# A change to a kernel

A Trainium2 kernel in raw Bass. Each change is traced through the code before it is run; then its result is given, and at the end why.

## The inputs

From the reference program:

~~~python
kernel_name = 'mk_vit_tower_cls_d1_tok_img768_r4_7d6f1a'
~~~

The reference program's inputs, by name, type and shape:

~~~text
x: float32 [16, 3, 96, 96]
cls_tok: float32 [1, 1, 192]
L0_tok_ln_gamma: float32 [3840]
L0_tok_ln_beta: float32 [3840]
L0_tok_W: float32 [3840, 192]
L0_tok_b: float32 [192]
L0_attn_w_q: float32 [192, 192]
L0_attn_b_q: float32 [192]
L0_attn_w_k: float32 [192, 192]
L0_attn_b_k: float32 [192]
L0_attn_w_v: float32 [192, 192]
L0_attn_b_v: float32 [192]
L0_attn_w_o: float32 [192, 192]
L0_attn_b_o: float32 [192]
L0_attn_bias_table: float32 [257, 12]
L0_ffn_router_w: float32 [192, 8]
L0_ffn_w_gate: float32 [8, 192, 192]
L0_ffn_w_up: float32 [8, 192, 192]
L0_ffn_w_down: float32 [8, 192, 192]
L0_ffn_ws_gate: float32 [192, 768]
L0_ffn_ws_up: float32 [192, 768]
L0_ffn_ws_down: float32 [768, 192]
L0_ffn_sg_w: float32 [192, 1]
L0_ffn_sg_b: float32 [1]
~~~

## The kernel

This version passes the check below. Parts that the changes do not touch are left out, as marked.

~~~python
from contextlib import ExitStack
import concourse.bass as bass
from concourse import mybir
F32 = mybir.dt.float32
F16 = mybir.dt.float16
ALU = mybir.AluOpType
ACT = mybir.ActivationFunctionType
AX = mybir.AxisListType
P = 128
IMAGES, POSITIONS, D = 16, 37, 192
N = IMAGES * POSITIONS
HALF = N // 2
TILES = 5
NPAD = TILES * P
REST = N - 4 * P
PATCH_DIM = 16 * 16 * 15
EPS = 1e-5
INNER, RING, RK = 6, 2, 96
CHUNKS = INNER + RING
SHIFTS = 5
HEADS, HD = 12, 16
GROUPS, LANES = 3, 4
BLOCK = GROUPS * POSITIONS
QROWS = 64 + POSITIONS
PAIRS = IMAGES // 2
HV = HD + 1
VW = GROUPS * HV
# ... lines 28 to 30 left out
QC, KC, VC, OC, RC = 0, 384, 768, 960, 1152
AW = RC + 9
QA, KA, QB, KB, VP = 0, 128, 256, 384, 512
RP = VP + RC - VC
PW = RP + 9
CROWS = 97
EXPERTS, HID, SHARED = 8, 192, 768
FT = (SHARED + EXPERTS * HID) // P
ST = SHARED // P
PIECES = 3
PT_ = FT // PIECES
SX, SW, SPIX, SPW, SK, SH, QKS = 64.0, 64.0, 16.0, 256.0, 16.0, 16.0, 64.0
# ... lines 43 to 46 left out
ABUF = 3
CONSTS = 128 + 2 * CHUNKS + 1 + D + GROUPS + EXPERTS
FRONT = 3 * P
# ... lines 50 to 57 left out
    half, r = divmod(f, 4)
# ... lines 59 to 61 left out
def vit_kernel(nc, x_inner, x_ring, w_inner, w_ring, gb, consts, j_rev, ind, tok_b, cls, tab,
               aw_a, aw_b, aw_c, f_a, f_b, f_d, gate_rows, out):
    with ExitStack() as ctx:
        def sb(name, shape, dt=F32):
            return ctx.enter_context(nc.sbuf_tensor(name, shape, dt))
        def sem(name):
            return ctx.enter_context(nc.semaphore(name))
        PS = ctx.enter_context(nc.psum_tensor("PS", [P, 8, 512], F32))
# ... lines 70 to 74 left out
        xsq = sb("xsq", [P, 9 * N])
        xsqv = xsq[:, 0:CHUNKS * NPAD].rearrange("p (c n) -> p c n", c=CHUNKS)
# ... lines 77 to 80 left out
        kscale = cst[:, 136:137]
        bmask = cst[:, 137:329]
        bones = cst[:, 329:332]
        cst_rank = cst[:, 332:340]
# ... lines 85 to 91 stand in the diff
        one = sb("one", [P, 1])
        oneh = sb("oneh", [P, 1], F16)
        xhl = sb("xhl", [P, CHUNKS * NPAD])
        xhlv = xhl[:, :].bitcast(F16).rearrange("p (k c n) -> p k c n", k=2, c=CHUNKS)
# ... lines 96 to 99 left out
        WHC = CHUNKS * (D + 1) // 2
        wh = whl[:, 0:WHC].bitcast(F16).rearrange("p (c d) -> p c d", c=CHUNKS)
# ... lines 102 to 108 left out
        small = sb("small", [P, 48, TILES])
        t1 = sb("t1", [P, TILES, D])
        h1 = sb("h1", [P, TILES, D])
        h2 = sb("h2", [P, TILES, D])
        hn = sb("hn", [P, TILES, 256])
# ... lines 114 to 118 left out
        XO = sb("XO", [CROWS, P], F16)
        CA, CC = wef[:, 0:NPAD], wef[0:CROWS, NPAD:2 * NPAD]
        awst = sb("awst", [P, 3, AW])
        WAh, WAl, WB = (sb(n, [P, PW], F16) for n in ("WAh", "WAl", "WB"))
        WC = sb("WC", [CROWS, PW], F16)
# ... lines 124 to 137 left out
        PT = xhl[0:BLOCK, 0:PAIRS * LANES * QROWS].rearrange("p (b r q) -> p b r q", b=PAIRS, r=LANES)
        rden = sb("rden", [QROWS, PAIRS // 2, 2 * LANES, GROUPS])
        cn = xs[0:QROWS, 0:PAIRS * 256].rearrange("p (b d) -> p b d", b=PAIRS)
        PC = PT_ * P
# ... lines 142 to 152 left out
        Gb = xs[:, 0:EXPERTS * N].rearrange("p (e n) -> p e n", e=EXPERTS)
        g8 = whl[:, 0:480].rearrange("p (k t e) -> p k t e", k=12, t=TILES)
        lg = whl[:, 480:525].rearrange("p (t e) -> p t e", t=TILES)
        Gf = whl[:, 525:565].rearrange("p (t e) -> p t e", t=TILES)
        GT = sb("GT", [EXPERTS, NPAD])
        work = vhl[:, 0:7 * HALF].rearrange("p (k n) -> p k n", k=7)
        silu, sgate, hf = work[:, 0:2], work[:, 2:4], work[:, 4:7]
# ... lines 160 to 167 stand in the diff
        d_w = [sem(f"d_w{i}") for i in range(4)]
        d_gb, d_cst, d_rows, d_tab = sem("d_gb"), sem("d_cst"), sem("d_rows"), sem("d_tab")
        d_aw = [sem(f"d_aw{k}") for k in range(3)]
# ... lines 171 to 175 left out
        names = """p_sq p_mn p_st p_bw p_cp p_cc p_main p_bias p_t p_k p_q p_v p_s p_pt p_av p_ct p_wo p_r p_gt p_gu p_dn p_end
                   a_first a_xh a_xsq a_s0 a_bw a_sqr a_cs a_aw a_wh a_sqrt a_hi a_k a_q a_v a_exp a_pth a_chi a_dup a_sig a_gt
# ... lines 178 to 181 left out
        S = {n: sem(n) for n in names}
        def bank(b, rows=P):
# ... lines 184 to 186 left out
        def yparts(cols, rows=P):
# ... lines 188 to 192 left out
        def values_tokens(t):
            t0 = t // 3 * HALF + t % 3 * VTILE
            return slice(t0, t0 + (VTILE, VTILE, HALF - VFULL)[t % 3])
        def values_bank(t):
            tok = values_tokens(t)
            c0 = D * (t in (1, 4))
            return PS[0:tok.stop - tok.start, (7, 7, 0, 1, 1, 2)[t], c0:c0 + D]
        def patch_out(t):
            c0 = D * (0, 1, 0, 0, 1)[t]
            return PS[:, (3, 3, 4, 5, 5)[t], c0:c0 + D]
        def bias_out(t):
            c0 = D * (t % 2)
            return PS[:, (6, 6, 7, 7, 0)[t], c0:c0 + D]
# ... lines 206 to 216 stand in the diff
            return w.rearrange("p (q c) -> p q c", q=2)
        def pair_cols(C, p, rows):
            c0 = 2 * p * POSITIONS
            return C[0:rows, c0:c0 + 2 * POSITIONS].rearrange("p (b q) -> p b q", b=2)
        def context_bank(i):
            return (6, 4, 5, 7)[i]
        def pair_queries(b, pr, k, rows):
            c0 = (2 * pr + k) * QROWS
            return PS[0:rows, b, c0:c0 + 2 * 64].rearrange("p (b q) -> p b q", b=2)[:, :, 0:POSITIONS]
        block = ctx.enter_context(nc.Block())
        @block.sync
        def _(sp):
            def load_pixels(i):
                rows, src = (P, x_inner[:, 2 * i:2 * i + 2, :]) if i < 3 else (RK, x_ring)
                sp.dma_start(xsv[0:rows, 2 * i:2 * i + 2, :], src).then_inc(d_x[i], 16)
            def load_weights(i):
# ... lines 233 to 235 left out
                else:
                    sp.dma_start(wring[0:RK, :, :], w_ring).then_inc(d_w[i], 16)
            sp.dma_start(gbs[:, :, :], gb).then_inc(d_gb, 16)
# ... lines 239 to 241 left out
            sp.wait_ge(S["v_aw0"], 1)
            sp.dma_start(awst[:, 0, :], aw_a).then_inc(d_aw[0], 16)
            sp.dma_start(awst[:, 1, :], aw_b).then_inc(d_aw[1], 16)
# ... lines 245 to 256 stand in the diff
                             vsrc[:, 3 * h:3 * h + 2].rearrange("p t g r c -> p t (g r c)")).then_inc(d_vw[h], 16)
                sp.wait_ge(S["a_v"], 3 * h + 3)
                sp.dma_start(v_rows[h * HALF + VFULL:(h + 1) * HALF, :],
                             vsrc[0:HALF - VFULL, 3 * h + 2].rearrange("p g r c -> p (g r c)")).then_inc(d_vw[h], 16)
            def values_in(h):
                sp.wait_ge(d_vw[h], 32)
                if h == 0:
                    sp.wait_ge(S["g_vz"], 1)
                src = v_rows[h * HALF:(h + 1) * HALF, :].rearrange("(b k) (g c) -> k b g c", k=POSITIONS, g=GROUPS)
# ... lines 266 to 269 left out
            for p in range(PIECES):
                if p == 0:
                    for k in range(3):
                        sp.wait_ge(d_aw[k], (16, 16, 48)[k])
                if p == 1:
# ... lines 275 to 277 left out
                    sp.wait_ge(S["p_av"], PAIRS)
                    sp.wait_ge(S["a_fw"], 6)
                    sp.wait_ge(S["v_fw"], 6)
                cols = slice(p * PC, (p + 1) * PC)
                sa, sbb, sd = stages(p)
                sp.dma_start(sa, f_a[:, :, cols]).then_inc(d_f[p], 16)
                sp.dma_start(sbb, f_b[:, :, cols]).then_inc(d_f[p], 16)
                sp.dma_start(sd, f_d[:, p * PT_:(p + 1) * PT_, :]).then_inc(d_f[p], 16)
            sp.wait_ge(S["a_gt"], 2)
            sp.dma_start(gate_rows[:, :], GT[:, 0:N]).then_inc(d_gt, 16)
            sp.wait_ge(d_gt, 16)
            for e in range(EXPERTS):
                sp.dma_start(Gb[:, e, :], gate_rows[e:e + 1, :].to_broadcast([P, N])).then_inc(d_g[e], 16)
            for t0, t1_ in ((0, 2), (2, 4)):
                sp.wait_ge(S["v_fin"], t1_)
                sp.dma_start(out[t0 * P:t1_ * P, :].rearrange("(t p) d -> p t d", p=P),
                             fin[:, t0:t1_, 0:D]).then_inc(d_out, 16)
            sp.wait_ge(S["v_fin"], TILES)
            sp.dma_start(out[4 * P:N, :], fin[0:REST, 4, 0:D]).then_inc(d_out, 16)
            sp.wait_ge(d_out, 48)
        @block.tensor
        def _(pe):
            mm = nc.tensor.matmul
            def beta_rows(i):
# ... lines 302 to 308 left out
                for n, (j, K, w) in enumerate(parts, 10 * i):
                    q = 32 * (n % 4)
                    last = mm(PS[q:q + 32, 2, 0:D], gbflat[0:K, j + 1:j + 33], w, start=(n < 4), stop=(n >= 28))
                if i == 3:
                    last.then_inc(S["p_bw"], 1)
            def square_rows(i):
                if i == 0:
                    pe.wait_ge(S["v_one"], 1)
                pe.wait_ge(S["a_xsq"], 2 * i + 2)
                K = P if i < 3 else RK
# ... lines 319 to 326 stand in the diff
                if i == 0:
                    pe.wait_ge(S["a_cs"], 1)
                pe.wait_ge(S["a_xh"], i + 1)
                pe.wait_ge(S["v_xl"], i + 1)
                K = P if i < 3 else RK
# ... lines 332 to 341 stand in the diff
                K = P if i < 3 else RK
                for j in (2 * i, 2 * i + 1):
                    for n, w in enumerate((wh, wl)):
                        q = 64 * (j % 2) + 32 * n
                        last = mm(PS[q:q + 32, 2, D:2 * D], oneh[0:K, :].to_broadcast([K, 32]), w[0:K, j, 0:D],
                                  start=False, stop=(i == 3), skip_group_check=True)
                if i == 3:
                    last.then_inc(S["p_cp"], 1)
# ... lines 350 to 358 left out
            def patch(j, t):
                K = P if j < INNER else RK
                tok = slice(t * P, (t + 1) * P)
                mm(patch_out(t), xh[0:K, j, tok], wh[0:K, j, 0:D], start=(j == 0 and t in (0, 2, 3)), stop=False,
                   skip_group_check=True)
                mm(patch_out(t), xl[0:K, j, tok], wh[0:K, j, 0:D], start=False, stop=False, skip_group_check=True)
                return mm(patch_out(t), xh[0:K, j, tok], wl[0:K, j, :], start=False, stop=(j == CHUNKS - 1),
                          skip_group_check=True)
            def patches(i):
                weights_ready(i)
                column_sums(i)
                for j in (2 * i, 2 * i + 1):
                    for t in range(TILES):
                        patch(j, t)
# ... lines 373 to 382 stand in the diff
                mm(PS[:, 0, 0:D], one[:, :].to_broadcast([P, P]), csparts[:, :], start=True,
                   stop=True).then_inc(S["p_cc"], 1)
            pe.wait_ge(S["v_one"], 1)
# ... lines 386 to 388 left out
            square_rows(0)
# ... lines 390 to 392 left out
            square_rows(1)
            mean_rows(1)
            beta_rows(2)
# ... lines 396 to 425 stand in the diff
            def transposes(n, banks, tiles):
                for t in tiles:
                    pe.wait_ge(S["v_hn"], TILES * n + t + 1)
                    oa = PS[:, banks[0], t * P:(t + 1) * P] if t < 3 else PS[:, banks[2], (t - 3) * P:(t - 2) * P]
                    ob = PS[:, banks[1], t * P:(t + 1) * P] if t < 3 else PS[:, banks[2], (t - 1) * P:t * P]
                    nc.tensor.transpose(oa, hn[:, t, 0:P], ident)
                    pe.wait_ge(S["a_dup"], TILES * n + t + 1)
                    nc.tensor.transpose(ob, hn[:, t, P:2 * P], ident).then_inc(S["p_t"], 1)
# ... lines 434 to 437 left out
                    pe.wait_ge(S["a_hi"], 4 * n + 2 * half + (1 if k == 0 else 2))
                if k in (3, 4):
                    pe.wait_ge(S["v_lo"], 4 * n + 2 * half + (1 if k == 3 else 2))
# ... lines 441 to 447 stand in the diff
                    tokens_ready(0, half, i)
                last = mm(PS[:, kq_bank(f), 0:HALF], wparts(c0, c0 + P)[i],
                          xparts(slice(half * HALF, (half + 1) * HALF))[i], start=(i == 0), stop=(i == 4))
                if i == 4:
                    last.then_inc(S["p_q" if q else "p_k"], 1)
# ... lines 453 to 457 left out
            def kq_second(f):
                if f >= 6:
                    pe.wait_ge(S["a_v"], f - 4)
# ... lines 461 to 466 stand in the diff
                    pe.wait_ge(S["v_lo"], 4)
                if i == 3:
                    pe.wait_ge(S["a_k"], 2)
                if i == 5:
                    pe.wait_ge(S["v_kb"], 2)
                for k, (w, x) in enumerate(zip(wparts(VP, VP + D), xparts(values_tokens(i)))):
                    last = mm(values_bank(i), x, w, start=(k == 0 and i not in (1, 4)), stop=(k == 4),
                              skip_group_check=True)
                last.then_inc(S["p_v"], 1)
            def scores(u):
# ... lines 477 to 481 left out
                for pair in range(2):
                    for bi in (0, 1):
                        b = 2 * (2 * u + pair) + bi
                        tok = slice(b * POSITIONS, (b + 1) * POSITIONS)
                        for g in range(GROUPS):
                            for r in range(LANES):
                                rows = slice(32 * r, 32 * r + 32)
                                col = pair * BLOCK + g * POSITIONS
                                last = mm(PS[64 * bi:64 * bi + POSITIONS, 3 + r, col:col + POSITIONS],
                                          Q32[rows, g // 2, tok], K32[rows, g, tok], start=False, stop=True,
                                          skip_group_check=True)
                last.then_inc(S["p_s"], 1)
            def pt(p):
# ... lines 495 to 500 left out
                for r in range(LANES):
                    last = nc.tensor.transpose(PS[0:BLOCK, (7, 0)[p % 2], r * QROWS:(r + 1) * QROWS],
                                               prob[:, u % 2, r, pair * BLOCK:(pair + 1) * BLOCK],
                                               ident[0:QROWS, 0:QROWS])
                last.then_inc(S["p_pt"], 1)
            def av(p):
# ... lines 507 to 512 left out
                for r in range(LANES):
                    for bi in (0, 1):
                        q0, q1 = (0, 64) if bi == 0 else (64, QROWS)
                        c0 = (p % 2) * LANES * VW + r * VW
                        last = mm(PS[q0:q1, 1 + p // 2 % 2, c0:c0 + VW], PT[:, p, r, q0:q1],
                                  vv[:, 2 * p + bi, :, r * HV:(r + 1) * HV],
                                  start=(p % 2 == 0 and r == 0), stop=True, skip_group_check=True)
                last.then_inc(S["p_av"], 1)
            def ct(p):
# ... lines 522 to 528 left out
                c0 = (p % 2) * 2 * QROWS
# ... lines 530 to 532 left out
            def wo(t):
# ... lines 534 to 537 left out
                tok = slice(t * P, (t + 1) * P)
                mm(attention_out(t), CA[:, tok], awst[:, 0, OC:OC + D], start=(t in (0, 2, 3)), stop=False,
                   skip_group_check=True)
                last = mm(attention_out(t), CC[:, tok], awst[0:CROWS, 2, OC:OC + D], start=False, stop=True,
                          skip_group_check=True)
                last.then_inc(S["p_wo"], 1)
            def keys_ready(half):
# ... lines 545 to 555 stand in the diff
            scores(1)
            kq_second(7)
            for t in (3, 4, 5):
                values(t)
# ... lines 560 to 586 left out
            def router():
# ... lines 588 to 590 left out
                for t in range(TILES):
                    tok = slice(t * P, (t + 1) * P)
                    for k, (x, w) in enumerate(zip(yparts(tok, CROWS), wparts(RP, RP + 9))):
                        mm(PS[:, 7, 9 * t:9 * t + 9], x, w, start=(t == 0 and k == 0), stop=False,
                           skip_group_check=True)
                    last = mm(PS[:, 7, 9 * t:9 * t + 9], XO[:, :], WC[:, RP:RP + 9], start=False, stop=True,
                              skip_group_check=True)
                last.then_inc(S["p_r"], 1)
            def gu(i, passes=STEADY):
# ... lines 600 to 603 left out
                if i == 1 and passes[0][0] == 0:
                    pe.wait_ge(S["v_h"], 2 * TILES)
                if i >= 2 and passes[0][0] == 0:
                    pe.wait_ge(S["v_hf"], i - 1)
                cols = slice(half * HALF, (half + 1) * HALF)
# ... lines 609 to 612 left out
                for k, m in passes:
                    if f == 0 and m == 0:
                        tokens_ready(1, half, k)
                    last = mm(PS[:, 3 + 2 * (i % 2) + m, 0:HALF], w5[m][k], x5[k], start=(k == 0), stop=(k == 4))
                if passes[-1][0] == 4:
                    last.then_inc(S["p_gu"], 1)
            def gates(k):
# ... lines 620 to 623 left out
                for t in (range(4) if k == 0 else (4,)):
                    last = nc.tensor.transpose(PS[0:EXPERTS, 7, t % 4 * P:(t % 4 + 1) * P], Gf[:, t, :], ident)
                last.then_inc(S["p_gt"], 1)
            def down(f):
# ... lines 628 to 632 left out
                if f == 0:
                    pe.wait_ge(S["v_pad"], 2)
                if f == ST:
                    pe.wait_ge(S["v_acc"], TILES)
                Dh, Dl = split(f // PT_)[3:]
                for t in range(TILES):
                    tok = slice(t * P, (t + 1) * P)
                    o = PS[:, t // 2, D * (t % 2):D * (t % 2) + D]
                    for k, (a, w) in enumerate(((ah, Dh), (al, Dh), (ah, Dl))):
                        last = mm(o, a[:, f % ABUF, tok], w[:, f % PT_, :], start=(f in (0, ST) and t % 2 == 0 and k == 0),
                                  stop=(f in (ST - 1, FT - 1) and k == 2), skip_group_check=True)
                    if f == FT - 1 and t in (1, 3):
                        last.then_inc(S["p_end"], 1)
                last.then_inc(S["p_dn"] if f < FT - 1 else S["p_end"], 1)
# ... lines 647 to 663 left out
        def _(act):
            A = nc.scalar.activation
            def squares(i):
                act.wait_ge(d_x[i], 16)
                K = P if i < 3 else RK
                for j in (2 * i, 2 * i + 1):
                    A(xsqv[0:K, j, 0:N], xsv[0:K, j, :], ACT.Square,
                      scale=cntroot[0:K, j:j + 1]).then_inc(S["a_xsq"], 1)
            def pixels(i):
                act.wait_ge(d_x[i], 16)
                K = P if i < 3 else RK
                A(xh[0:K, 2 * i:2 * i + 2, 0:N], xsv[0:K, 2 * i:2 * i + 2, :], ACT.Copy,
                  scale=SPIX).then_inc(S["a_xh"], 1)
            nc.scalar.dma_start(cst[:, :], consts).then_inc(d_cst, 16)
            act.wait_ge(S["g_tab"], 1)
            for r0 in (0, 64):
                nc.scalar.dma_start(tabs[r0:r0 + 36, :, :], tab[0:36]).then_inc(d_tab, 16)
                nc.scalar.dma_start(tabs[r0 + 36:r0 + 37, :, :], tab[36:37]).then_inc(d_tab, 16)
# ... lines 682 to 688 stand in the diff
            def first_shift(i):
                act.wait_ge(d_w[i], 16)
                for j in (2 * i, 2 * i + 1):
                    A(we[:, j, :], slabv[:, 0, j, :], ACT.Identity, scale=gbs[:, 0, j:j + 1]).then_inc(S["a_s0"], 1)
            def weights_high(i):
                K = P if i < 3 else RK
                if i < 3:
                    act.wait_ge(S["v_fold"], 2 * (SHIFTS - 1) * (i + 1))
                else:
                    act.wait_ge(S["v_ring"], RING)
                A(wh[0:K, 2 * i:2 * i + 2, 0:D], we[0:K, 2 * i:2 * i + 2, :], ACT.Copy, scale=SPW).then_inc(S["a_wh"], 1)
            first_shift(0)
            pixels(0)
            squares(0)
            weights_high(0)
            first_shift(1)
            pixels(1)
            squares(1)
            weights_high(1)
# ... lines 708 to 744 stand in the diff
                Ah, _, Bw, Dh, _ = split(p)
                k, m = divmod(q, 2)
                W, st = (Ah, Bw, Dh)[k], stages(p)[k]
                part = slice(3 * m, 3 * m + 3) if k == 2 else slice(m, m + 1)
                A(W[:, part], st[:, part], ACT.Copy, scale=SW).then_inc(S["a_fw"], 1)
            def root(k):
                row, tiles, ready = NORMS[k]
                act.wait_ge(S["v_stat"], ready)
                A(small[:, row + 1, tiles[0]:tiles[-1] + 1], small[:, row, tiles[0]:tiles[-1] + 1],
                  ACT.Sqrt).then_inc(S["a_sqrt"], 1)
            def high_parts(n, banks, part):
                a, b = ((PS[:, banks[0], 0:FRONT], PS[:, banks[1], 0:FRONT]) if part == 0 else
                        (PS[:, banks[2], 0:2 * P], PS[:, banks[2], 2 * P:4 * P]))
                cols = slice(0, FRONT) if part == 0 else slice(FRONT, NPAD)
                act.wait_ge(S["p_t"], TILES * n + (3, 5)[part])
                if n == 1 and part == 0:
                    act.wait_ge(S["p_v"], VTILES)
                A(XAh[:, cols], a, ACT.Copy, scale=SX).then_inc(S["a_hi"], 1)
                A(XB[:, cols], b, ACT.Copy, scale=SX).then_inc(S["a_hi"], 1)
            def copies(n, tiles):
                for t in tiles:
                    act.wait_ge(S["v_hn"], TILES * n + t + 1)
                    A(hn[:, t, D:256], hn[:, t, P:D], ACT.Copy).then_inc(S["a_dup"], 1)
            def kq_high(f):
                q, g, half = kq_product(f)
                cols = slice(half * HALF, (half + 1) * HALF)
# ... lines 771 to 773 left out
                if q:
                    A(Q32[:, g, cols], PS[:, kq_bank(f), 0:HALF], ACT.Copy, scale=QKS / XW).then_inc(S["a_q"], 1)
                else:
                    A(K32[:, 0, cols], PS[:, kq_bank(f), 0:HALF], ACT.Copy, scale=keven[:, :])
                    A(K32[:, 1, cols], PS[:, kq_bank(f), 0:HALF], ACT.Copy, scale=kodd[:, :]).then_inc(S["a_k"], 1)
            def values_copy(t):
                act.wait_ge(S["p_v"], (2, 2, 3, 5, 5, 6)[t])
                if t == 0:
                    act.wait_ge(S["g_v1"], 1)
                o = values_bank(t)
# ... lines 784 to 795 stand in the diff
            A(small[:, 46, 0:1], one[:, :], ACT.Exp)
            copies(0, (3, 4))
            ffn_high(0, 0)
# ... lines 799 to 808 left out
            def exps(u):
# ... lines 810 to 812 left out
                A(prob[:, u % 2], sdif[:, u % 2], ACT.Exp, scale=1.0 / (4 * QKS)).then_inc(S["a_exp"], 1)
# ... lines 814 to 822 left out
            def ctx_high(i):
                act.wait_ge(S["p_ct"], 2 * i + 2)
                for k, (C, rows) in enumerate(((CA, P), (CC, CROWS))):
                    for pr in (0, 1):
                        last = A(pair_cols(C, 2 * i + pr, rows), pair_queries(context_bank(i), pr, k, rows), ACT.Copy)
                last.then_inc(S["a_chi"], 2)
            def weights_copy(p):
                act.wait_ge(S["p_pt"], p + 1)
                A(PT[:, p].rearrange("p r q -> p (r q)"), PS[0:BLOCK, (7, 0)[p % 2], 0:LANES * QROWS],
                  ACT.Copy).then_inc(S["a_pth"], 1)
# ... lines 833 to 850 left out
            def alpha_tanh():
                act.wait_ge(S["v_lg"], 1)
                A(small[:, 31, :], lg[:, :, 8], ACT.Tanh, scale=0.5).then_inc(S["a_sig"], 1)
            def gate_tanh():
                act.wait_ge(S["v_dif"], 1)
                A(small[:, 30, :], small[:, 36, :], ACT.Tanh, scale=0.5).then_inc(S["a_sig"], 1)
            def silu_step(i):
# ... lines 858 to 860 left out
                A(silu[:, i % 2, :], PS[:, 3 + 2 * (i % 2), 0:HALF], ACT.Silu, scale=1.0 / XW).then_inc(S["a_silu"], 1)
            def act_high(i):
# ... lines 863 to 866 left out
                A(ah[:, f % ABUF, half * HALF:(half + 1) * HALF], hf[:, i % 3, :], ACT.Copy).then_inc(S["a_ah"], 1)
            def gate_copy(k):
                act.wait_ge(S["p_gt"], k + 1)
                c0, c1 = ((0, 512), (512, NPAD))[k]
                A(GT[:, c0:c1], PS[0:EXPERTS, 7, 0:c1 - c0], ACT.Copy).then_inc(S["a_gt"], 1)
# ... lines 872 to 893 left out
        def _(pool):
            G = nc.gpsimd
# ... lines 896 to 900 left out
            G.tensor_tensor(tab6[:, :, :], tabs[:, :, 0:6], tabs[:, :, 6:12], ALU.add).then_inc(S["g_mk"], 1)
            pool.wait_ge(S["g_mk"], 1)
            G.tensor_tensor(tab6[:, :, 0:3], tab6[:, :, 0:3], tab6[:, :, 3:6], ALU.add).then_inc(S["g_mk"], 1)
            pool.wait_ge(S["g_mk"], 2)
            G.tensor_tensor(mksum[:, :], tab6[:, :, 0], tab6[:, :, 1], ALU.add).then_inc(S["g_mk"], 1)
            pool.wait_ge(S["g_mk"], 3)
            G.tensor_tensor(mksum[:, :], mksum[:, :], tab6[:, :, 2], ALU.add).then_inc(S["g_mk"], 1)
# ... lines 908 to 910 left out
            for c0 in (0, 64):
                last = G.tensor_scalar(mkf[:, c0:c0 + POSITIONS], mksum[:, :], 16.0 / HEADS, None, ALU.mult)
            last.then_inc(S["g_mk"], 1)
# ... lines 914 to 932 left out
            G.memset(CC[:, N:NPAD], 0.0).then_inc(S["g_rows"], 1)
            def gated(i):
# ... lines 935 to 940 left out
                cols = slice(half * HALF, (half + 1) * HALF)
                G.tensor_tensor(sgate[:, i % 2, :], silu[:, i % 2, :], Gb[:, f_expert(f)[0], cols],
                                ALU.mult).then_inc(S["g_sg"], 1)
            def act_low(i):
                f, half = half_block(i)
                cols = slice(half * HALF, (half + 1) * HALF)
# ... lines 947 to 957 left out
        def _(dve):
            V = nc.vector
            V.memset(one[:, :], 1.0)
            V.memset(oneh[:, :], 1.0).then_inc(S["v_one"], 1)
            V.memset(inds[:, :], 0.0).then_inc(S["v_ind"], 1)
            V.memset(awst[64:CROWS, 2, :], 0.0).then_inc(S["v_aw0"], 1)
            V.memset(xh[:, :, N:NPAD], 0.0)
            V.memset(xl[:, :, N:NPAD], 0.0)
# ... lines 966 to 973 stand in the diff
            def pixels_low(i):
                K = P if i < 3 else RK
                dve.wait_ge(S["a_xh"], i + 1)
                V.scalar_tensor_tensor(out=xl[0:K, 2 * i:2 * i + 2, 0:N], in0=xsv[0:K, 2 * i:2 * i + 2, :], scalar=SPIX,
                                       in1=xh[0:K, 2 * i:2 * i + 2, 0:N], op0=ALU.mult,
                                       op1=ALU.subtract).then_inc(S["v_xl"], 1)
            dve.wait_ge(d_gb, 16)
            def weights_low(i):
                K = P if i < 3 else RK
# ... lines 983 to 986 left out
            def fold(i):
                dve.wait_ge(d_w[i], 16)
                for s in range(1, SHIFTS):
                    for j in (2 * i, 2 * i + 1):
# ... lines 991 to 994 left out
                        V.scalar_tensor_tensor(out=we[:, j, :], in0=slabv[:, s, j, :],
                                               scalar=gbs[:, 0, s * INNER + j:s * INNER + j + 1], in1=we[:, j, :],
                                               op0=ALU.mult, op1=ALU.add).then_inc(S["v_fold"], 1)
# ... lines 998 to 1003 left out
                V.tensor_scalar(we[0:RK, INNER + j, :], wring[0:RK, j, :], gbs[0:RK, 0, 30 + j:31 + j], None,
                                ALU.mult).then_inc(S["v_ring"], 1)
            pixels_low(3)
# ... lines 1007 to 1031 stand in the diff
                Ah, Al, Bw, Dh, Dl = split(p)
                k, m = divmod(q, 2)
                W, hi, st, r0 = (Al, Bw, Dl)[k], (Ah, Bw, Dh)[k], stages(p)[k], (0, 64, 0)[k]
                part = slice(3 * m, 3 * m + 3) if k == 2 else slice(m, m + 1)
# ... lines 1036 to 1042 stand in the diff
                stat[0] += 1
                dve.wait_ge(S["v_stat"], stat[0])
            def rsqrt(k, scale=1.0):
                row, tiles, ready = NORMS[k]
                v, sd, r, a, b, rs, o = (small[:, row + i, tiles[0]:tiles[-1] + 1] for i in (0, 1, 2, 3, 4, 5, 9))
                assert stat[0] == ready
                dve.wait_ge(S["a_sqrt"], k + 1)
                step(V.reciprocal(r, sd))
                if scale == 1.0:
                    rs = r
                else:
                    V.tensor_scalar(rs, r, scale, None, ALU.mult)
                step(V.tensor_tensor(a, r, r, ALU.mult))
                step(V.scalar_tensor_tensor(out=b, in0=a, scalar=-0.5, in1=v, op0=ALU.mult, op1=ALU.mult))
                step(V.scalar_tensor_tensor(out=o, in0=b, scalar=1.5, in1=rs, op0=ALU.add, op1=ALU.mult))
            nmean, nsq = small[:, 6, :], small[:, 7, :]
            def centred(t):
                dve.wait_ge(S["p_main"], (2, 2, 3, 5, 5)[t])
                V.scalar_tensor_tensor(out=t1[:, t, :], in0=csum[:, :], scalar=small[:, 6, t:t + 1],
# ... lines 1062 to 1072 stand in the diff
                centred(t)
            rsqrt(0, 1.0 / (SPIX * SPW))
            bn = [0]
            def residual(n, op, tiles):
                src = (h1, h2)[n]
                for t in tiles:
                    op(t).then_inc(S["v_h"], 1)
                for t in tiles:
                    dve.wait_ge(S["v_h"], TILES * n + t + 1)
# ... lines 1082 to 1097 left out
            def low_parts(n, banks, part):
                a, b = ((PS[:, banks[0], 0:FRONT], PS[0:64, banks[1], 0:FRONT]) if part == 0 else
                        (PS[:, banks[2], 0:2 * P], PS[0:64, banks[2], 2 * P:4 * P]))
                cols = slice(0, FRONT) if part == 0 else slice(FRONT, NPAD)
                for k, (dst, src, hi) in enumerate(((XAl[:, cols], a, XAh[:, cols]),
                                                     ((XC, YC)[n][0:64, cols], b, XB[0:64, cols]))):
                    dve.wait_ge(S["a_hi"], 4 * n + (k + 1 if part == 0 else 4))
                    V.scalar_tensor_tensor(out=dst, in0=src, scalar=SX, in1=hi, op0=ALU.mult,
                                           op1=ALU.subtract).then_inc(S["v_lo"], 1)
            def add_patches(t):
                dve.wait_ge(S["v_c"], t + 1)
                dve.wait_ge(S["p_bias"], (2, 2, 4, 4, 5)[t])
                return V.scalar_tensor_tensor(
                    out=h1[:, t, :], in0=t1[:, t, :], scalar=small[:, 9, t:t + 1],
                    in1=bias_out(t), op0=ALU.mult, op1=ALU.add)
# ... lines 1113 to 1137 stand in the diff
                s = PS[0:QROWS, 3:7, 0:SCOLS].rearrange("p r (h k) -> p r h k", k=POSITIONS)
                V.tensor_reduce(mx[:, u % 2], s, AX.X, ALU.max).then_inc(S["v_max"], 1)
                dve.wait_ge(S["v_max"], u + 1)
                if u >= 2:
                    dve.wait_ge(S["a_exp"], u - 1)
                V.tensor_tensor(sdif[:, u % 2].rearrange("p r (h k) -> p r h k", k=POSITIONS), s,
                                mx[:, u % 2].unsqueeze(3).to_broadcast([QROWS, LANES, 6, POSITIONS]),
                                ALU.subtract).then_inc(S["v_sub"], 1)
            def normalise(i):
# ... lines 1147 to 1151 left out
                V.tensor_tensor(cn[:, 2 * i:2 * i + 2, 0:D].rearrange("p k (r g d) -> p k r g d", r=LANES, g=GROUPS),
                                o[:, :, :, 0:HD].rearrange("p (k r) g d -> p k r g d", k=2),
                                rden[:, i].rearrange("p (k r) g -> p k r g", k=2).unsqueeze(4).to_broadcast(
                                    [QROWS, 2, LANES, GROUPS, HD]), ALU.mult).then_inc(S["v_cn"], 2)
# ... lines 1156 to 1175 left out
            V.memset(al[:, :, N:NPAD], 0.0).then_inc(S["v_pad"], 1)
# ... lines 1177 to 1180 left out
            dve.wait_ge(S["p_t"], TILES)
# ... lines 1182 to 1217 left out
            def gate_split():
                dve.wait_ge(S["a_sig"], 1)
                V.tensor_scalar(small[:, 38, :], small[:, 31, :], 0.5 / (SH * SW), 0.5 / (SH * SW), ALU.mult,
                                ALU.add).then_inc(S["v_gate"], 1)
                gate[0] += 1
                gstep(V.tensor_scalar(both, small[:, 31, :], -0.25, 0.25, ALU.mult, ALU.add))
            def gate_values():
                dve.wait_ge(S["a_sig"], 2)
                gstep(V.tensor_tensor(small[:, 40, :], small[:, 30, :], both, ALU.mult))
                V.tensor_tensor(small[:, 42, :], both, small[:, 40, :], ALU.add).then_inc(S["v_gate"], 1)
                gate[0] += 1
                gstep(V.tensor_tensor(small[:, 43, :], both, small[:, 40, :], ALU.subtract))
                V.tensor_tensor(g8[:, 9], g8[:, 4], over8(small[:, 42, :]), ALU.mult).then_inc(S["v_gate"], 1)
                gate[0] += 1
                gstep(V.tensor_tensor(g8[:, 10], g8[:, 8], over8(small[:, 43, :]), ALU.mult))
                V.tensor_tensor(Gf[:, :, :], g8[:, 9], g8[:, 10], ALU.add).then_inc(S["v_gx"], 1)
            def product(i):
# ... lines 1235 to 1237 left out
                if two_experts(f) or f == FT - 1:
                    dve.wait_ge(d_g[f_expert(f)[0]], 16)
                    dve.wait_ge(d_g[f_expert(f)[1]], 16)
                    cols = slice(half * HALF, (half + 1) * HALF)
                    e0, e1 = f_expert(f)
                    for r0, r1, e in ((0, 64, e0), (64, P, e1)) if e0 != e1 else ((0, P, e0),):
                        last = V.tensor_tensor(sgate[r0:r1, i % 2, :], silu[r0:r1, i % 2, :],
                                               Gb[r0:r1, e, cols], ALU.mult)
                    last.then_inc(S["v_sg"], 1)
# ... lines 1247 to 1258 left out
            for i in range(2, 2 * FT):
# ... lines 1260 to 1272 left out
                if i == 2 * ST + 3:
                    dve.wait_ge(S["p_dn"], ST)
                    for t in range(TILES):
                        V.scalar_tensor_tensor(out=acc[:, t, :], in0=PS[:, t // 2, D * (t % 2):D * (t % 2) + D],
                                               scalar=small[:, 38, t:t + 1], in1=h2[:, t, :], op0=ALU.mult,
                                               op1=ALU.add).then_inc(S["v_acc"], 1)
# ... lines 1279 to 1300 left out
def _pad_rows(a, rows=P):
# ... lines 1302 to 1315 left out
    for py in range(6):
# ... lines 1317 to 1329 left out
    rows = np.arange(P)
# ... lines 1331 to 1378 left out
~~~

## The check

Each version is built for the chip and then run in the instruction-level simulator with its race detector on. The run must end, and the outputs must be finite and agree with the reference within bounds. A version can fail by a data race, a semaphore race, a deadlock, NaN or inf, wrong values, a read of memory that it has not written, or a refusal by the build. The simulator fills memory that was never written with NaN and refuses most reads of bytes that still belong to an earlier tile.

## Change 1, to the kernel above

~~~diff
--- before.py
+++ after.py
@@ -85,7 +85,6 @@
         cntroot = cst[:, 340:348]
         jrev = sb("jrev", [QROWS, POSITIONS])
         inds = sb("inds", [P, NPAD])
-        tokb = sb("tokb", [P, D])
         bc = sb("bc", [P, 2 * D])
         biasrow, csparts = bc[:, 0:D], bc[:, D:2 * D]
         tabs = sb("tabs", [QROWS, POSITIONS, HEADS])
@@ -160,8 +159,8 @@
         ahlv = kq[:, 0:ABUF * NPAD].bitcast(F16).rearrange("p (k b n) -> p k b n", k=2, b=ABUF)
         ah, al = ahlv[:, 0], ahlv[:, 1]
         acc = t1
-        sqrows = hn[:, 0:3, :].rearrange("p t d -> p (t d)")[:, 0:NPAD]
-        mrows = h2[:, :, :].rearrange("p t d -> p (t d)")[:, 0:NPAD]
+        sumrows = h2[:, :, :].rearrange("p t d -> p (t d)")[:, 0:NPAD]
+        pick = sb("pick", [P, 3])
         gbflat = gbs[:, :, :].rearrange("p k c -> p (k c)")
         fin = hn
         d_x = [sem(f"d_x{i}") for i in range(4)]
@@ -206,11 +205,13 @@
         def attention_out(t):
             c0 = D * (0, 1, 0, 0, 1)[t]
             return PS[:, (3, 3, 4, 5, 5)[t], c0:c0 + D]
-        def lane_cols(w, slot):
-            return w.rearrange("p (r s d) -> p s r d", r=LANES, s=2)[:, slot]
-        def head_cols(rows, k, q, g):
-            raw = awst[rows, k, (KC if q else QC) + g * P:(KC if q else QC) + (g + 1) * P]
-            return raw.rearrange("p (r c d) -> p c r d", r=LANES, c=2)[:, 0]
+        def lane_cols(w, g):
+            return w[:, QA:QB].rearrange("p (q r s d) -> p s q r d", q=2, r=LANES, s=2)[:, g]
+        def head_cols(rows, k, g):
+            raw = awst[rows, k, 0:VC].rearrange("p (q c) -> p q c", q=2)[:, :, g * P:(g + 1) * P]
+            return raw.rearrange("p q (r c d) -> p c q r d", r=LANES, c=2)[:, 0]
+        def sum_half(half):
+            return (slice(0, 2 * P), slice(2 * P, N))[half]
         def third_cols(rows, k):
             return awst[rows, k, 0:VC].rearrange("p (q c) -> p q c", q=2)[:, :, 2 * P:3 * P]
         def third_packed(w):
@@ -245,12 +246,13 @@
             sp.dma_start(awst[0:64, 2, :], aw_c[0:64, :]).then_inc(d_aw[2], 16)
             for r0 in (64, 96):
                 sp.dma_start(awst[r0:r0 + 1, 2, :], aw_c[r0:r0 + 1, :]).then_inc(d_aw[2], 16)
-            sp.dma_start(tokb[0:1, :], tok_b).then_inc(d_rows, 16)
-            sp.dma_start(tokb[32:33, :], cls).then_inc(d_rows, 16)
             sp.wait_ge(S["v_ind"], 1)
             sp.dma_start(inds[31:P:32, :], ind[0:1, :].to_broadcast([4, NPAD])).then_inc(d_rows, 16)
             sp.dma_start(inds[0:1, :], ind[0:1, :]).then_inc(d_rows, 16)
             sp.dma_start(inds[32:33, :], ind[1:2, :]).then_inc(d_rows, 16)
+            sp.wait_ge(S["a_bw"], 1)
+            sp.dma_start(biasrow[0:1, :], tok_b).then_inc(d_rows, 16)
+            sp.dma_start(biasrow[32:33, :], cls).then_inc(d_rows, 16)
             def values_out(h):
                 sp.wait_ge(S["a_v"], 3 * h + 2)
                 sp.dma_start(v_rows[h * HALF:h * HALF + VFULL, :].rearrange("(t p) c -> p t c", p=VTILE),
@@ -319,8 +321,9 @@
                 for j in (2 * i, 2 * i + 1):
                     for half in (0, 1):
                         q = 64 * half + 32 * (j % 2)
-                        last = mm(PS[q:q + 32, 6 + half, 0:HALF], one[0:K, :].to_broadcast([K, 32]),
-                                  xsqv[0:K, j, half * HALF:(half + 1) * HALF], start=(i == 0), stop=(i == 3))
+                        cols = sum_half(half)
+                        last = mm(PS[q:q + 32, 6 + half, 0:cols.stop - cols.start], one[0:K, :].to_broadcast([K, 32]),
+                                  xsqv[0:K, j, cols], start=(i == 0), stop=(i == 3))
                 if i == 3:
                     last.then_inc(S["p_sq"], 1)
             def mean_rows(i):
@@ -332,10 +335,11 @@
                 for n, x in enumerate((xh, xl)):
                     for j in (2 * i, 2 * i + 1):
                         for half in (0, 1):
-                            q = 64 * half + 32 * (j % 2)
-                            last = mm(PS[q:q + 32, half, 0:HALF], wh[0:K, j, D:D + 1].to_broadcast([K, 32]),
-                                      x[0:K, j, half * HALF:(half + 1) * HALF], start=(i == 0 and n == 0),
-                                      stop=(i == 3 and n == 1), skip_group_check=True)
+                            q = 64 * (1 - half) + 32 * (j % 2)
+                            cols = sum_half(half)
+                            last = mm(PS[q:q + 32, half, 0:cols.stop - cols.start],
+                                      wh[0:K, j, D:D + 1].to_broadcast([K, 32]), x[0:K, j, cols],
+                                      start=(i == 0 and n == 0), stop=(i == 3 and n == 1), skip_group_check=True)
                 if i == 3:
                     last.then_inc(S["p_mn"], 1)
             def column_sums(i):
@@ -373,10 +377,10 @@
             def statistics():
                 pe.wait_ge(S["a_sqr"], 2)
                 pe.wait_ge(S["v_mr"], 2)
-                for k, rows in enumerate((mrows, sqrows)):
-                    for t in range(TILES):
-                        last = mm(PS[:, 1, 8 * k + t:8 * k + t + 1], rows[:, t * P:(t + 1) * P], one[:, :],
-                                  start=(k == 0 and t == 0), stop=True, skip_group_check=True)
+                for t in range(TILES):
+                    c0 = int(t >= 2)
+                    last = mm(PS[:, 1, 2 * t:2 * t + 2], sumrows[:, t * P:(t + 1) * P], pick[:, c0:c0 + 2],
+                              start=(t == 0), stop=True, skip_group_check=True)
                 last.then_inc(S["p_st"], 1)
             def column_total():
                 pe.wait_ge(S["a_bw"], 1)
@@ -396,30 +400,38 @@
             patches(1)
             mean_rows(2)
             patches(2)
-            square_rows(2)
             beta_rows(3)
             mean_rows(3)
+            square_rows(2)
             square_rows(3)
             weights_ready(3)
             column_sums(3)
-            for t in range(TILES):
-                if t == 2:
-                    statistics()
-                if t == 3:
-                    column_total()
+            def last_patches(t):
                 patch(CHUNKS - 2, t)
                 patch(CHUNKS - 1, t).then_inc(S["p_main"], 1)
-            pe.wait_ge(S["a_bw"], 3)
-            pe.wait_ge(d_rows, 80)
-            pe.wait_ge(S["a_cs"], 2)
-            for t in range(TILES):
+            def bias(t):
+                if t == 0:
+                    pe.wait_ge(d_rows, 80)
+                if t == 4:
+                    pe.wait_ge(S["a_cs"], 2)
                 tok = slice(t * P, (t + 1) * P)
                 mm(bias_out(t), inds[:, tok], biasrow[:, :],
                    start=(t % 2 == 0), stop=True, skip_group_check=True).then_inc(S["p_bias"], 1)
+            for t in (0, 1):
+                last_patches(t)
+            statistics()
+            last_patches(2)
+            column_total()
+            for t in (0, 1, 2):
+                bias(t)
+            for t in (3, 4):
+                last_patches(t)
+            for t in (3, 4):
+                bias(t)
             def keep_warm(bank, n):
                 for _ in range(n):
                     mm(PS[:, bank, :], WAh[:, 0:P], WAh[:, 0:512], start=True, stop=True)
-            pe.wait_ge(S["a_aw"], 5)
+            pe.wait_ge(S["a_aw"], 3)
             for name, count, n in (("v_stat", 5, 6), ("v_h", 3, 6), ("v_stat", 9, 6), ("v_stat", 10, 4)):
                 pe.wait_ge(S[name], count)
                 keep_warm(1, n)
@@ -441,7 +453,7 @@
             def kq_pass(f, i):
                 q, g, half = kq_product(f)
                 if f == 0 and i in (0, 2, 4):
-                    pe.wait_ge(S["a_aw"], 5 + 5 * (i // 2))
+                    pe.wait_ge(S["a_aw"], 3 + 3 * (i // 2))
                     pe.wait_ge(S["v_awl"], 5 + 5 * (i // 2))
                 c0 = ((KA, KB), (QA, QB))[q][g]
                 if f in (0, 4):
@@ -461,6 +473,7 @@
                 for i in range(5):
                     kq_pass(f, i)
             def values(i):
+                pe.wait_ge(S["a_aw"], 12)
                 pe.wait_ge(S["v_awl"], 18)
                 if i >= 2:
                     pe.wait_ge(S["a_hi"], 4)
@@ -545,11 +558,11 @@
                 pe.wait_ge(S["a_k"], half + 1)
                 pe.wait_ge(S["v_kb"], half + 1)
                 pe.wait_ge(S["a_q"], 2 * half + 2)
-            values(0)
-            values(1)
             pe.wait_ge(S["g_mk"], 7)
             keys_ready(0)
             scores(0)
+            values(0)
+            values(1)
             values(2)
             for f in (4, 5, 6):
                 kq_second(f)
@@ -682,7 +695,7 @@
                 nc.scalar.dma_start(jrev[r0:r0 + 36, :], j_rev[0:36, :]).then_inc(d_tab, 16)
                 nc.scalar.dma_start(jrev[r0 + 36:r0 + 37, :], j_rev[36:37, :]).then_inc(d_tab, 16)
             act.wait_ge(S["v_one"], 1)
-            A(small[:, 47, 0:1], one[:, :], ACT.Square).then_inc(S["a_first"], 1)
+            A(small[:, 47, 0:1], one[:, :], ACT.Sqrt).then_inc(S["a_first"], 1)
             act.wait_ge(d_cst, 16)
             A(wh[:, :, D:D + 1].rearrange("p c o -> p (c o)"), cnt, ACT.Copy).then_inc(S["a_cs"], 1)
             act.wait_ge(d_gb, 16)
@@ -708,37 +721,32 @@
             first_shift(2)
             pixels(2)
             weights_high(2)
+            squares(2)
             pixels(3)
-            squares(2)
+            weights_high(3)
             squares(3)
-            weights_high(3)
             high_of = ((WAh, slice(0, P)), (WB, slice(0, P)), (WC, slice(0, CROWS)))
             def queries_keys_high(k):
                 W, rows = high_of[k]
                 act.wait_ge(d_aw[k], (16, 16, 48)[k])
-                for q in (0, 1):
-                    for g in (0, 1):
-                        A(lane_cols(W[rows, (QA, KA)[q]:(QA, KA)[q] + P], g), head_cols(rows, k, q, g), ACT.Copy,
-                          scale=SW).then_inc(S["a_aw"], 1)
+                for g in (0, 1):
+                    A(lane_cols(W[rows], g), head_cols(rows, k, g), ACT.Copy, scale=SW).then_inc(S["a_aw"], 1)
                 A(third_packed(W[rows, QB:VP]), third_cols(rows, k), ACT.Copy, scale=SW).then_inc(S["a_aw"], 1)
             def values_high(k):
                 W, rows = high_of[k]
                 A(W[rows, VP:PW], awst[rows, k, VC:AW], ACT.Copy, scale=SW).then_inc(S["a_aw"], 1)
+            queries_keys_high(0)
+            queries_keys_high(1)
             act.wait_ge(S["p_sq"], 1)
             for half in (0, 1):
                 rows = slice(64 * half, 64 * half + 64)
-                A(sqrows[rows, half * HALF:(half + 1) * HALF], PS[rows, 6 + half, 0:HALF],
-                  ACT.Copy).then_inc(S["a_sqr"], 1)
-            queries_keys_high(0)
+                cols = sum_half(half)
+                A(sumrows[rows, cols], PS[rows, 6 + half, 0:cols.stop - cols.start], ACT.Copy).then_inc(S["a_sqr"], 1)
             act.wait_ge(S["p_cp"], 1)
             A(bc[:, :], PS[:, 2, 0:2 * D], ACT.Copy).then_inc(S["a_bw"], 1)
+            queries_keys_high(2)
             act.wait_ge(S["p_cc"], 1)
             A(csum[:, :], PS[:, 0, 0:D], ACT.Copy, scale=1.0 / 32).then_inc(S["a_cs"], 1)
-            def bias_rows():
-                act.wait_ge(d_rows, 80)
-                act.wait_ge(S["a_bw"], 1)
-                A(biasrow[0:1, :], tokb[0:1, :], ACT.Copy).then_inc(S["a_bw"], 1)
-                A(biasrow[32:33, :], tokb[32:33, :], ACT.Copy).then_inc(S["a_bw"], 1)
             def ffn_high(p, q):
                 if q == 0:
                     act.wait_ge(d_f[p], 48)
@@ -784,12 +792,9 @@
                 A(vsrc[0:o.shape[0], t, :, :, 0:HD], o.rearrange("p (r g d) -> p g r d", r=LANES, g=GROUPS), ACT.Copy,
                   scale=1.0 / XW).then_inc(S["a_v"], 1)
             root(0)
-            bias_rows()
-            queries_keys_high(1)
-            queries_keys_high(2)
-            root(1)
             for k in range(3):
                 values_high(k)
+            root(1)
             copies(0, range(3))
             root(2)
             high_parts(0, (1, 2, 0), 0)
@@ -966,8 +971,11 @@
             V.memset(XC[64:CROWS, :], SX)
             V.memset(XO[0:64, :], 0.0)
             V.memset(XO[64:CROWS, :], SX)
-            V.memset(mrows[:, :], 0.0)
-            V.memset(sqrows[:, :], 0.0).then_inc(S["v_pad"], 1)
+            V.memset(sumrows[:, :], 0.0)
+            V.memset(pick[:, 0:3:2], 1.0)
+            V.memset(pick[:, 1:2], 0.0)
+            V.memset(pick[0:64, 0:3:2], 0.0)
+            V.memset(pick[0:64, 1:2], 1.0).then_inc(S["v_pad"], 1)
             dve.wait_ge(d_cst, 16)
             V.tensor_scalar(kodd[:, :], kscale, -1.0 / SK, None, ALU.mult).then_inc(S["v_kk"], 1)
             V.tensor_scalar(keven[:, :], kscale, 1.0 / SK, 1.0 / XW, ALU.mult, ALU.add).then_inc(S["v_kk"], 1)
@@ -1007,25 +1015,24 @@
             weights_low(3)
             dve.wait_ge(S["p_mn"], 1)
             for half in (0, 1):
-                rows = slice(64 * half, 64 * half + 64)
-                V.tensor_copy(mrows[rows, half * HALF:(half + 1) * HALF],
-                              PS[rows, half, 0:HALF]).then_inc(S["v_mr"], 1)
+                rows = slice(64 * (1 - half), 64 * (1 - half) + 64)
+                cols = sum_half(half)
+                V.tensor_copy(sumrows[rows, cols], PS[rows, half, 0:cols.stop - cols.start]).then_inc(S["v_mr"], 1)
             low_of = ((WAl, WAh, slice(0, P)), (WB, WB, slice(64, P)), (WC, WC, slice(96, CROWS)))
             def queries_keys_low(k):
                 W, hi, rows = low_of[k]
-                dve.wait_ge(S["a_aw"], 5 * k + 5)
+                dve.wait_ge(S["a_aw"], 3 * k + 3)
                 for q in (0, 1):
-                    c0 = (QA, KA)[q]
                     for g in (0, 1):
-                        V.scalar_tensor_tensor(out=lane_cols(W[rows, c0:c0 + P], g), in0=head_cols(rows, k, q, g),
-                                               scalar=SW, in1=lane_cols(hi[rows, c0:c0 + P], g), op0=ALU.mult,
+                        V.scalar_tensor_tensor(out=lane_cols(W[rows], g)[:, q], in0=head_cols(rows, k, g)[:, q],
+                                               scalar=SW, in1=lane_cols(hi[rows], g)[:, q], op0=ALU.mult,
                                                op1=ALU.subtract).then_inc(S["v_awl"], 1)
                 V.scalar_tensor_tensor(out=third_packed(W[rows, QB:VP]), in0=third_cols(rows, k), scalar=SW,
                                        in1=third_packed(hi[rows, QB:VP]), op0=ALU.mult,
                                        op1=ALU.subtract).then_inc(S["v_awl"], 1)
             def values_low(k):
                 W, hi, rows = low_of[k]
-                dve.wait_ge(S["a_aw"], 16 + k)
+                dve.wait_ge(S["a_aw"], 10 + k)
                 V.scalar_tensor_tensor(out=W[rows, VP:PW], in0=awst[rows, k, VC:AW], scalar=SW, in1=hi[rows, VP:PW],
                                        op0=ALU.mult, op1=ALU.subtract).then_inc(S["v_awl"], 1)
             def ffn_low(p, q):
@@ -1036,7 +1043,8 @@
                 dve.wait_ge(S["a_fw"], 6 * p + q + 1)
                 V.scalar_tensor_tensor(out=W[r0:P, part], in0=st[r0:P, part], scalar=SW, in1=hi[r0:P, part],
                                        op0=ALU.mult, op1=ALU.subtract).then_inc(S["v_fw"], 1)
-            queries_keys_low(0)
+            for k in range(3):
+                queries_keys_low(k)
             stat = [0]
             def step(instruction):
                 instruction.then_inc(S["v_stat"], 1)
@@ -1062,11 +1070,12 @@
                                        in1=patch_out(t), op0=ALU.mult,
                                        op1=ALU.add).then_inc(S["v_c"], 1)
             dve.wait_ge(S["p_st"], 1)
-            step(V.tensor_scalar(nmean, PS[:, 1, 0:TILES], -1.0 / (32 * PATCH_DIM), None, ALU.mult))
+            sums = PS[:, 1, 0:2 * TILES].rearrange("p (t k) -> p k t", k=2)
+            step(V.tensor_scalar(nmean, sums[:, 0], -1.0 / (32 * PATCH_DIM), None, ALU.mult))
             step(V.scalar_tensor_tensor(out=nsq, in0=nmean, scalar=-1.0 / SPIX ** 2, in1=nmean, op0=ALU.mult,
                                         op1=ALU.mult))
-            step(V.scalar_tensor_tensor(out=small[:, 3, :], in0=PS[:, 1, 8:8 + TILES], scalar=1.0 / (32 * PATCH_DIM),
-                                        in1=nsq, op0=ALU.mult, op1=ALU.add))
+            step(V.scalar_tensor_tensor(out=small[:, 3, :], in0=sums[:, 1], scalar=1.0 / (32 * PATCH_DIM), in1=nsq,
+                                        op0=ALU.mult, op1=ALU.add))
             step(V.tensor_scalar(small[:, 0, :], small[:, 3, :], 0.0, EPS, ALU.max, ALU.add))
             dve.wait_ge(S["a_cs"], 2)
             for t in (0, 1):
@@ -1113,25 +1122,24 @@
             centred(2)
             residual(0, add_patches, (0, 1, 2))
             variances(1)
-            queries_keys_low(1)
+            values_low(0)
             rsqrt(1)
             for t in (3, 4):
                 centred(t)
             normed(0, range(3))
             residual(0, add_patches, (3, 4))
             variances(2)
-            queries_keys_low(2)
             def keys_third(f):
                 _, _, half = kq_product(f)
                 dve.wait_ge(S["p_k"], 2 * half + 2)
                 V.tensor_scalar(K32[:, 2, half * HALF:(half + 1) * HALF], PS[:, kq_bank(f), 0:HALF], 0.5 / XW, None,
                                 ALU.mult).then_inc(S["v_kb"], 1)
+            low_parts(0, (1, 2, 0), 0)
             rsqrt(2)
-            low_parts(0, (1, 2, 0), 0)
             normed(0, (3, 4))
-            for k in range(3):
-                values_low(k)
             keys_third(1)
+            values_low(1)
+            values_low(2)
             low_parts(0, (1, 2, 0), 1)
             def differences(u):
                 dve.wait_ge(S["p_s"], u + 1)
~~~

### Trace

1. Hunks in order.
 - `tokb` goes; `mrows`/`sqrows` become one `sumrows` on `h2`; `pick` [P, 3] is new.
 - `lane_cols`/`head_cols` take queries and keys together; `sum_half` splits tokens 256/336.
 - SP: `tok_b` and `cls` go straight into `biasrow`, behind `a_bw` ≥ 1.
 - PE: squares (banks 6, 7) and means (banks 0, 1) use the new split, means on swapped partitions; `statistics` uses `pick`; squares 2 and 3, the last patches and bias are reordered; `a_aw` counts change; `scores(0)` precedes `values(0)`.
 - ACT: dummy Sqrt; squares, weights and queries/keys reordered; `bias_rows` gone; `values_high` moved up.
 - DVE: memsets of `sumrows` and `pick`; new copies; low parts reordered; `sums` view.

2. Does every cell of `sumrows` get the right data? Squares half 0 go to partitions 0 and 32 of bank 6 and are copied to rows 0:64, columns 0:256; half 1 goes to rows 64:128, columns 256:592. Means use q = 64*(1-half): half 0 fills rows 64:128, columns 0:256, and half 1 rows 0:64, columns 256:592. The four blocks are disjoint and cover 592 columns; 592:640 hold the memset zero. Widths 256 and 336 fit one bank of 512.

3. Does `pick` select properly? After four memsets, columns 0 and 2 are 0 in rows 0:64 and 1 in 64:128; column 1 is the reverse. Tiles 0 and 1 (columns 0:256) use columns 0,1: rows 64:128 give the mean, rows 0:64 the square. Tiles 2 to 4 use columns 1,2: rows 0:64 give the mean, rows 64:128 the square. Output columns 2t and 2t+1 match `"p (t k) -> p k t"`. The 32-fold duplicates are still divided by 32.

4. Do the bits of bank 1 work? Only t=0 has `start`; the Trainium skill's PSUM page says this clears the whole bank in the written quadrants, so later tiles find clear bits and overwrite. Mean data there was already taken, since `pe.wait_ge(S["v_mr"], 2)` precedes. Each DVE operation on `sums` has one PSUM input, which is legal.

5. Are the overlapping `pick` memsets ordered? `V.memset(pick[:, 0:3:2], 1.0)` and `V.memset(pick[0:64, 0:3:2], 0.0)` both write rows 0:64, on one DVE queue, with no semaphore. One memset of column 1 lies between them, and the same spacing separates the two column 1 writes. The skill's VectorE page calls the queue strict FIFO and reports stale same-engine reads, where one intervening operation removes the staleness; it reports no reversed writes. PE reads only after `v_mr` 2, from a later DVE instruction. The final values stand; how the race detector treats this write pair is the residual risk.

6. Is `sumrows` cleared before ACT writes it? ACT waits `p_sq`, raised by `square_rows(3)`, now after `mean_rows(3)`, which waits `v_xl` 4; those DVE instructions follow the memsets. That closes it.

7. Does the bias row arrive in time? ACT writes `bc` and raises `a_bw` to 1; SP waits for it and then overwrites rows 0 and 32. `d_rows` receives three `inds` DMAs and two row DMAs, 5 × 16 = 80, the only count PE waits for. `column_total` reads `csparts`, the other half of `bc`. SP's new wait blocks nothing upstream: `gb`, pixels, weights and `awst` loads are issued before it, and `p_cp` needs no SP load behind it.

8. Bank reuse by the bias: banks 6 and 7 were read by ACT before `a_sqr` 2, which `statistics` waited for; bank 0 is written by `bias(4)` after `a_cs` 2. `bias(1)` and `bias(3)` follow the `start` of their bank. `p_main` still rises in tile order; `add_patches(2)` waits `p_bias` 4, and PE reaches `bias(3)` without needing DVE beyond that point. No cycle.

9. Counts of `a_aw`: 3 per `queries_keys_high`, so 3, 6, 9, then 10, 11, 12. DVE waits 3k+3 and 10+k; PE waits 3, 6, 9 and 12. `v_awl` gives 5, 10, 15, then 16 to 18, matching 5+5*(i//2) and 18. `keep_warm` reads `WAh[:, 0:512]`, fully written at count 3.

10. Are the merged copies the same data? `lane_cols` splits 256 columns as 2·4·2·16; q=0 starts at QA=0, q=1 at KA=128. `head_cols` splits 768 into halves at 0 and 384, which are QC and KC. Both sides are [rows, 2, 4, 16], three free dims within the 4-D layout; DVE indexes one q, leaving two.

11. Could the early `queries_keys_low(2)` hang? It waits for `a_aw` 9; ACT needs `p_sq` and `p_cp` first; PE reaches both with `weights_low(3)` and `pixels_low(3)`, earlier on DVE. `v_mr` is also raised before. It closes.

12. `low_parts(0, …, 0)` before `rsqrt(2)`: it needs `a_hi` 2, ACT issues that after `root(2)`, whose `variances(2)` steps precede; transposes 0 to 2 need `normed(0, range(3))`, also earlier. The last `keep_warm` needs `v_stat` 10, inside `rsqrt(1)`. `keys_third(1)` needs `v_awl` 15, already met; `values_low(1)` and `(2)` follow it, and their PE use is later still.

13. `scores(0)` before `values(0)`: it needs `a_q` 2. Whether ACT places a first-half query copy after `values_copy(0)` lies in left-out lines. Printed `keys_ready(0)` guards the reads of Q32 and K32, and values use banks 7, 0, 1, 2 against 3 to 6. `kq_second(6)` and `(7)` still follow `values(0..2)`.

14. ACT reorder: `weights_high(3)` waits `v_ring`, which DVE raises before `pixels_low(3)`, so `squares(3)` behind it is reachable. `a_xsq` still rises 2 per group in order.

15. Forecast: no certain fault is found. The riskiest new access is the overlapped `pick` writes, closed by DVE FIFO order and the `v_mr` wait; next is the left-out ACT order around `scores(0)`. A pass is expected.

Verdict before the run: it passes the check (chance of passing: 75 in 100).

### Result

The version failed with a data race.

~~~text
RaceCondition: Single-core race (core 0)
WRITE(pick) without proper synchronization with prior op WRITE(pick) which is DVE instruction #11, but this WRITE is only synchronized with DVE instructions through #0.
Prior Instruction I-2363 : DVE Memset out=[dt.float32@pick_set:[[3, 128], [2, 2]]] mode=Const constant=1065353216 
Current Instruction I-2365 : DVE Memset out=[dt.float32@pick_set:[[3, 64], [2, 2]]] mode=Const constant=0 
~~~

## Trying a fix

Step 5 saw the write pair but wrongly closed it by queue order. I-2363 (DVE #11) is `V.memset(pick[:, 0:3:2], 1.0)`: 128 partitions, two columns at step 2, constant 1065353216, which is 1.0. I-2365 is `V.memset(pick[0:64, 0:3:2], 0.0)`: the same columns on 64 of those partitions. No DVE wait separates them, and the message credits I-2365 only with instructions through #0. Queue order, even with one memset between, is therefore not accepted as completion of the earlier write.

The two column 1 memsets repeat the slip: `pick[:, 1:2]` is rewritten on `pick[0:64, 1:2]`. A repair can supply a wait or an explicit drain between the writes, or disjoint writes. Restricting the first two memsets to rows 64:128 mends both pairs and needs no new semaphore count.

~~~diff
--- before.py
+++ after.py
@@ -973,6 +973,6 @@
             V.memset(XO[64:CROWS, :], SX)
             V.memset(sumrows[:, :], 0.0)
-            V.memset(pick[:, 0:3:2], 1.0)
-            V.memset(pick[:, 1:2], 0.0)
+            V.memset(pick[64:P, 0:3:2], 1.0)
+            V.memset(pick[64:P, 1:2], 0.0)
             V.memset(pick[0:64, 0:3:2], 0.0)
             V.memset(pick[0:64, 1:2], 1.0).then_inc(S["v_pad"], 1)
~~~

The four memsets now write disjoint cells: two row halves times two column sets. All 128 × 3 cells are still written, with the same final values, and the `v_pad` increment stays on the last memset. PE still reads `pick` only behind `v_mr` 2. No count or space changes. The remaining risk is a fault that this early stop hid, likeliest in the reordered products around `scores(0)`, where left-out lines matter. A pass is expected. Chance of passing: 82 in 100.

The patched version passed the check.

The run confirms that the four disjoint memsets pass the check with the outputs intact; the patched version was not run on a chip. The patch cures the fault: no cell of `pick` is written twice, and no wait is added. It gives up nothing of the change. The column 0 and 2 edit and the column 1 edit were run together, so neither is proven alone, and the printed lines show no further place to mend.

## Why change 1 failed

The rule comes from the check's message: on the DVE queue, program order alone does not count as ordering two overlapping writes to SBUF. Before the change, `mrows` and `sqrows` were separate buffers, each cleared by one memset, so no two memsets there overlapped.

Whether a chip would be harmed is unsettled here: the run shows only that the race detector found no wait between the two writes.

The trace in hindsight. Step 5 found the exact pair, then let it go with "The final values stand". It named the race detector's treatment as the residual risk, yet relied on queue order and one intervening memset. Step 15 repeated this by calling the writes "closed by DVE FIFO order" and adding the `v_mr` wait, which orders PE's read and not the two writes.

The printed code pointed the other way. `step` follows each increment of `v_stat` with `dve.wait_ge(S["v_stat"], stat[0])` on the same engine. The neighbouring memsets of `XO[0:64, :]` and `XO[64:CROWS, :]` are split into disjoint rows. The later DVE copies over the cleared `sumrows` come only after `dve.wait_ge(S["p_mn"], 1)`, a round trip through PE, whose `mean_rows` waits for `v_xl`.

Step 5 also credits strict FIFO to the VectorE page; the PSUM page states it. The VectorE page warns that the DRAIN is no data-visibility fence.

To carry over. When two instructions on the DVE queue write some of the same SBUF bytes, look for a semaphore wait between them that covers the first write, or make the writes disjoint; in this check, DVE queue order and an unrelated memset in between did not count as one.
